# A change to a kernel

A Trainium2 kernel in raw Bass. Each change is traced through the code before it is run; then its result is given, and at the end why.

## The inputs

The reference program's inputs, by name, type and shape:

~~~text
x: float32 [16, 256, 32, 32]
L0_conv_Wp: float32 [768, 256]
L0_conv_bp: float32 [768]
L0_conv_Wo: float32 [256, 256]
L0_conv_bo: float32 [256]
L1_conv_norm_w: float32 [256]
L1_conv_norm_b: float32 [256]
L1_conv_qkv_w: float32 [768, 256]
L1_conv_proj_w: float32 [256, 256]
L1_conv_proj_b: float32 [256]
~~~

## The kernel

This version passes the check below. Parts that the changes do not touch are left out, as marked.

~~~python
import numpy as np
import concourse.bass as bass
import concourse.mybir as mybir
from contextlib import ExitStack
F32 = mybir.dt.float32
F32R = mybir.dt.float32r
ALU = mybir.AluOpType
ACT = mybir.ActivationFunctionType
AX = mybir.AxisListType
P = 128
B, C, HW = 16, 256, 32 * 32
HEADS, D = 4, 64
CC = C // P
JT = HW // P
HALF = 512
IT = HALF // P
# ... lines 17 to 19 left out
Q_SCALE = D ** -0.5
L1_SCALE = C ** -0.5
LEAD = 6
LAG = 2
PRO, BODY, LAST = "prologue", "body", "last"
LOOPS = B - 1
def heads(*hs):
    return [("H", h, c) for h in hs for c in range(2)]
L1_UNITS = [("L", 0, 1), ("L", 0, 0)]
REST_UNITS = [("H", 2, 1)] + heads(3)
NEXT_TILES = [(REST_UNITS[i // IT], i % IT) for i in range(LEAD)]
def tiles_of(units, gen):
    return [(u, it, gen) for u in units for it in range(IT)]
SCHEDULE = {
    PRO: (9 + LEAD, None,
        {0: "w0", 1: "w1", 2: "w2", 3: "K0", 4: "Q0", 5: "w3", 6: "w4", 7: "w5", 8: "Va", 9: "Vb", 14: "Q1", 16: "K1"},
# ... lines 36 to 48 stand in the diff
    units = {PRO: first_units, BODY: REST_UNITS + first_units + L1_UNITS, LAST: REST_UNITS + L1_UNITS}[kind]
    lead_in, gap, fill, stat, do = SCHEDULE[kind]
    real = tiles_of(units, 0)
    order = [None] * lead_in + real
# ... lines 53 to 62 left out
SLOTS = {k: make_slots(k) for k in (PRO, BODY, LAST)}
# ... lines 64 to 68 left out
def finished(slots, s):
    return [slots[k]["tile"][0] for k in value_slots(slots, s) if slots[k]["tile"][1] == IT - 1]
def ring_order(kind):
    out = []
    for sl in SLOTS[kind]:
# ... lines 74 to 87 stand in the diff
    u, it, _ = slots[k]["tile"]
    return [(u, 2 * it), (u, 2 * it + 1)]
def order_of(pick):
    return {k: pick(k) for k in (PRO, BODY, LAST)}
def done_fills(kind, skip=()):
# ... lines 93 to 96 left out
NO_HI = ("W0", "W1")
ORDER = {
    "ring_full": order_of(ring_order),
    "t_full": order_of(lambda k: per_slot(k, lambda sl, s: jts(sl, s) if sl[s]["tile"] else [])),
# ... lines 101 to 111 stand in the diff
    "acc_done": order_of(lambda k: per_slot(k, finished)),
    "split_hi": order_of(lambda k: tasks(k, ("x0", "x1", "y0", "y1", "VS", "O0", "O1a", "O1b", "h0", "h1"))),
    "split_lo": order_of(lambda k: tasks(k, ("x0", "x1", "y0", "y1", "O0", "O1a", "O1b", "h0", "h1"))),
    "v3_lo": order_of(lambda k: tasks(k, ("VS",))),
# ... lines 116 to 122 left out
class At:
    def __init__(self, kind, n):
        self.kind, self.n = kind, n
    def base(self, name):
        o = ORDER[name]
        if self.kind == PRO:
            return 0
        if self.kind == BODY:
            return self.n * len(o[BODY]) + len(o[PRO])
        return LOOPS * len(o[BODY]) + len(o[PRO]) - len([k for k in o[BODY] if k in NEXT_X])
    def back(self, name, key):
        before = [BODY] if self.kind == LAST else [PRO, BODY]
        found = {len(ORDER[name][k]) - ORDER[name][k].index(key) - 1 for k in before}
        assert len(found) == 1, (name, key, found)
        return found.pop()
    def of(self, name, key, previous=False):
# ... lines 139 to 145 stand in the diff
        if tile in ORDER[name][self.kind]:
            return self.of(name, tile)
        return self.of(name, (tile[0], tile[1], 1), previous=True)
    def of_unit(self, name, u):
        if (u, 0) in ORDER[name][self.kind]:
            return self.of(name, (u, 0))
        return self.of(name, (u, 1), previous=True)
    def ring_buffer(self, key):
        first = 0 if self.kind == PRO else len(ORDER["ring_full"][PRO])
        return (first + ORDER["ring_full"][self.kind].index(key)) % 2
def build_program(nc, x, Wp, bp, Wo, bo, norm_w, norm_b, qkv_w, proj_w, proj_b, out):
    x_t = x.rearrange("b (cc p) h w -> b cc p (h w)", p=P)
    out_t = out.rearrange("b (cc p) h w -> b cc p (h w)", p=P)
    ctx = ExitStack()
    with ctx:
        def sb(name, shape, dt=F32):
# ... lines 162 to 167 stand in the diff
        chan_lo = sb("chan_lo", [P, CC, HW], F32R)
        q_st = sb("q_st", [P, HEADS, HW], F32R)
# ... lines 170 to 176 stand in the diff
        og_hi = sb("og_hi", [P, CC, HW], F32R)
        og_lo = sb("og_lo", [P, CC, HW], F32R)
        v1_hi = sb("v1_hi", [P, JT, C], F32R)
        v1_lo = sb("v1_lo", [P, JT, C], F32R)
# ... lines 181 to 183 left out
        wo_lo = sb("wo_lo", [P, CC, C], F32R)
        a_hi = sb("a_hi", [P, CC, C], F32R)
        a_lo = sb("a_lo", [P, CC, C], F32R)
        b_hi = sb("b_hi", [P, CC, C], F32R)
# ... lines 188 to 199 stand in the diff
        varp = sb("varp", [P, CC])
        mhalf = sb("mhalf", [P, CC])
        rstd = sb("rstd", [P, CC])
        ga = sb("ga", [P, CC])
# ... lines 204 to 209 stand in the diff
        pj_t = probs[:, 5, 0:2 * C].rearrange("p (a c) -> p a c", c=C)
        rows = nc.dram_tensor("rden_rows", [2, HALF], F32, kind="Internal").ap()
        ring = [ctx.enter_context(nc.psum_tensor(f"ring{i}", [P, HW], F32)) for i in range(2)]
        tbank = [ctx.enter_context(nc.psum_tensor(f"tbank{i}", [P, HALF], F32)) for i in range(2)]
# ... lines 214 to 228 stand in the diff
        stored = sem("stored")
        wp_loaded, w_loaded, vec_loaded, const_made, bias_scaled = sem("wp_loaded"), sem("w_loaded"), sem("vec_loaded"), sem("const_made"), sem("bias_scaled")
        K_COPIES, Q_COPIES = 6, 3
        CHAIN = 3
        block = ctx.enter_context(nc.Block())
        def buf(unit, it):
            return unit[2] * IT + it
        def row_of(kind, u):
            if u[2] == 1:
                return rden_row[:, :]
            if u in (("H", 3, 0), ("H", 0, 0)):
# ... lines 240 to 248 stand in the diff
            return x_stage[:, :] if pair == 1 else o_f[:, 0, :]
        def stage_tasks(sl, kind, n):
            return [d for d in sl["do"] if not (final_pass(kind, n) and d in NEXT_X)]
        def attention_part(name):
            half = "ab".find(name[2:]) if name[2:] else None
            return int(name[1]), slice(0, HW) if half is None else slice(half * HALF, (half + 1) * HALF)
        def image_passes(kind, n):
            return 0 if kind == PRO else n if kind == BODY else LOOPS
# ... lines 257 to 261 left out
        def projections(kind, n):
            return 1 if kind == PRO else n + 2
        def sp_part(sp, kind, n):
# ... lines 265 to 268 left out
            def copy(dst, src, done):
                sp.dma_start(dst, src).then_inc(done, 16)
# ... lines 271 to 310 left out
            def spread_row(u, gen=0, reuse=None):
                sp.wait_ge(rden_unit, at.of("rden_unit", (u, gen)))
                row, cols = rows[u[2]].rearrange("(t p) -> p t", p=P), u[2] * IT
                sp.dma_start(row[:, 0:2], rden[:, cols:cols + 2], allow_slow_non_contiguous=True).then_inc(row_sent, 16)
                if reuse:
                    sp.wait_ge(S[reuse[0]], at.of(*reuse))
                sp.dma_start(row[:, 2:4], rden[:, cols + 2:cols + 4], allow_slow_non_contiguous=True).then_inc(row_sent, 16)
                sp.wait_ge(row_sent, 32 * at.of("rden_unit", (u, gen)))
                part = row_rows(u)
                sp.dma_start(row_of(kind, u)[part, :], rows[u[2]:u[2] + 1].to_broadcast([part.stop - part.start, HALF])
                             ).then_inc(row_back[u[2]], 16)
# ... lines 322 to 329 left out
            H21, H30, H31, H00, H01, H10, H11, H20 = REST_UNITS + heads(0, 1) + [("H", 2, 0)]
            if kind == PRO:
# ... lines 332 to 340 left out
                sp.wait_ge(split_lo, at.of("split_lo", "y0"))
# ... lines 342 to 345 left out
            elif kind == BODY:
# ... lines 347 to 354 left out
                duplicate_k(1)
                spread_row(H10, reuse=("ring_full", (H11, IT - 1, 0)))
                if another:
                    sp.wait_ge(split_lo, at.of("split_lo", "h1"))
# ... lines 359 to 378 stand in the diff
        def pe_part(pe, kind, n):
            at = At(kind, n)
            slots = SLOTS[kind]
            ring_keys = ORDER["ring_full"][kind]
            def products(dst, terms, start=True, stop=True):
                for i, (lhs, rhs) in enumerate(terms):
                    last = nc.tensor.matmul(dst, lhs, rhs, start=start and i == 0,
                                            stop=stop and i == len(terms) - 1)
                return last
            def take_ring(key):
                i = ring_keys.index(key)
                if i >= 2:
                    old, previous = ring_keys[i - 2], False
                elif kind == PRO:
                    return ring[at.ring_buffer(key)]
                else:
# ... lines 395 to 402 stand in the diff
            def scores(tile):
                (layer, h, c), it, gen = tile
                dst = take_ring(tile)
                q = slice((c * IT + it) * P, (c * IT + it + 1) * P)
                if layer == "H":
                    if c == 0 and it == 0 and h % 2 == 0:
                        pe.wait_ge(lo_done, at.of("lo_done", f"K{h // 2}"))
                        pe.wait_ge(k_dup[h // 2], projections(kind, n) * K_COPIES * 16)
                        pe.wait_ge(q_moved[h // 2], projections(kind, n) * Q_COPIES * 16)
# ... lines 412 to 415 left out
                else:
                    if tile[0] == L1_UNITS[0] and it == 0:
                        pe.wait_ge(lo_done, at.of("lo_done", "g1"))
# ... lines 419 to 423 left out
                last.then_inc(ring_full, 1)
            def by_channel(dst, w_hi, w_lo, a_h, a_l):
                for j in range(2):
                    cols = slice(j * HALF, (j + 1) * HALF)
# ... lines 428 to 437 left out
                return last
            def filler(name):
                dst = take_ring(name)
# ... lines 441 to 458 stand in the diff
                            (raw_l1[:, a, m * P:(m + 1) * P], raw_l1[:, 2 + a, :]) for a in range(2)])
                elif name == "w5":
                    pe.wait_ge(lo_done, at.of("lo_done", "w3"))
# ... lines 462 to 464 left out
                elif name[0] in "QK":
                    t, pair = "QK".index(name[0]), int(name[1])
                    if kind == PRO:
                        pe.wait_ge(lo_done, at.of("lo_done", "w1"))
                        pe.wait_ge(split_hi, at.of("split_hi", "x1"))
                        pe.wait_ge(split_lo, at.of("split_lo", "x1"))
                    elif name == "K0":
                        pe.wait_ge(split_hi, at.base("split_hi"))
                        pe.wait_ge(split_lo, at.base("split_lo"))
                    cols = slice(pair * P, (pair + 1) * P)
# ... lines 475 to 479 left out
                elif name[0] == "W":
                    pe.wait_ge(split_hi, at.of("split_hi", "O1b"))
                    pe.wait_ge(split_lo, at.of("split_lo", "O1b"))
                    cols = slice(int(name[1]) * P, (int(name[1]) + 1) * P)
                    last = by_channel(dst, [wo_hi[:, cc, cols] for cc in range(CC)],
                                      [wo_lo[:, cc, cols] for cc in range(CC)], og_hi, og_lo)
                elif name[0] == "g":
                    pe.wait_ge(split_hi, at.of("split_hi", "h1"))
                    pe.wait_ge(split_lo, at.of("split_lo", "h1"))
                    cols = slice(int(name[1]) * P, (int(name[1]) + 1) * P)
# ... lines 490 to 494 left out
                last.then_inc(ring_full, 1)
            def stat(name):
                if name == "bo":
                    pe.wait_ge(vec_loaded, 10 * 16)
                    pe.wait_ge(lo_done, at.of("lo_done", "w2"))
                    for m in range(CC):
                        last = products(acc[1][:, m:m + 1], [
                            (w[:, cc, m * P:(m + 1) * P].bitcast(F32), bias0[:, 2, cc:cc + 1])
                            for cc in range(CC) for w in (wo_hi, wo_lo)])
                    last.then_inc(stat_full, 1)
# ... lines 505 to 529 stand in the diff
                for u, jt in jts(slots, s):
                    i = ORDER["t_full"][kind].index((u, jt))
                    first, final = jt == 0, jt == JT - 1
                    if first:
                        k = order.index(u)
                        if u[0] == "L":
                            pe.wait_ge(acc_done, at.base("acc_done") + k)
                        elif kind != PRO and k < 2:
                            pe.wait_ge(acc_done, at.base("acc_done"))
                        elif k >= 2:
# ... lines 540 to 547 stand in the diff
                            pe.wait_ge(v3_lo, at.base("v3_lo"))
                        if u == L1_UNITS[0]:
                            pe.wait_ge(lo_done, at.of("lo_done", "vb"))
                    pe.wait_ge(thi_done, at.base("t_full") + i + 1)
                    hi, lo = pt_hi[:, jt % 4, :], pt_lo[:, jt % 4, :]
                    if u[0] == "H":
                        v = v_st[:, u[1], jt, :]
                        nc.tensor.matmul(acc[u[2]][:, :], v, hi, start=first, stop=False)
                        pe.wait_ge(tlo_done, at.base("t_full") + i + 1)
                        last = nc.tensor.matmul(acc[u[2]][:, :], v, lo, start=False, stop=final)
                    else:
# ... lines 559 to 562 left out
                        pe.wait_ge(tlo_done, at.base("t_full") + i + 1)
# ... lines 564 to 584 left out
        def act_part(act, kind, n):
            at = At(kind, n)
            slots = SLOTS[kind]
            def upper(dst, src, **kw):
                return nc.scalar.activation(dst, src, ACT.Identity, **kw)
            def exponent(tile):
                u, it, _ = tile
# ... lines 592 to 598 stand in the diff
                act.wait_ge(ring_full, at.of("ring_full", name))
                if name in ("w0", "w1"):
                    cc = int(name[1])
# ... lines 602 to 611 left out
                elif name[0] in "QK":
                    t, pair = "QK".index(name[0]), int(name[1])
                    dst = (q_st, k_hh)[t]
                    if kind == PRO:
                        if name == "K0":
                            act.wait_ge(vec_loaded, 10 * 16)
                            nc.scalar.activation(bias0[:, 0, :], bias0[:, 0, :], ACT.Copy,
                                                 scale=Q_SCALE).then_inc(bias_scaled, 1)
# ... lines 620 to 648 left out
            def task(name):
                if name[0] in "xy":
# ... lines 651 to 655 left out
                    upper(chan_hi[:, cc, :], stage_of(name)).then_inc(split_hi, 1)
                elif name == "VS":
                    if kind == BODY:
                        act.wait_ge(pv_done, at.of("pv_done", (("H", 3, 1), JT - 1)))
                    act.wait_ge(hi_done, at.of("hi_done", "Vb"))
                    upper(v_st[:, HEADS - 1, :, 0:D],
                          x_stage[:, 0:JT * D].rearrange("p (j d) -> p j d", d=D)).then_inc(split_hi, 1)
                elif name[0] == "O":
                    if name == "O0":
                        act.wait_ge(o_scaled, at.of("o_scaled", ("H", 1, 1)))
                        if kind == BODY:
                            act.wait_ge(ring_full, at.of("ring_full", (L1_UNITS[1], IT - 1, 0)))
                    else:
                        act.wait_ge(o_scaled, at.of("o_scaled", ("H", 3, "ab".index(name[2]))))
                    pair, cols = attention_part(name)
                    upper(og_hi[:, pair, cols], o_f[:, pair, cols]).then_inc(split_hi, 1)
                elif name in ("s0", "s1"):
                    m = int(name[1])
                    act.wait_ge(stat_taken, at.of("stat_taken", "G1"))
                    if m == 1:
                        act.wait_ge(stats_done, at.of("stats_done", "s0"))
                    nc.scalar.activation(o_f[:, 1, :], resid[:, m, :], ACT.Square, bias=ngm[:, m:m + 1],
# ... lines 678 to 687 stand in the diff
                    return
                act.wait_ge(pv_done, at.of("pv_done", (u, JT - 1)))
                if h == 0 and c == 0:
                    act.wait_ge(q_moved[0], projections(kind, n) * Q_COPIES * 16)
                if h == 2 and c == 0 and kind == BODY:
# ... lines 693 to 698 stand in the diff
                for u in [] if last_slot else done:
                    take_lower(u)
                if sl["tile"]:
                    for u, jt in jts(slots, s):
                        i = ORDER["t_full"][kind].index((u, jt))
                        act.wait_ge(t_full, at.base("t_full") + i + 1)
                        if i >= 4 or kind != PRO:
                            act.wait_ge(pv_done, at.base("t_full") + i + 1 - 4)
# ... lines 707 to 719 stand in the diff
            def lower(dst, src, hi, scale=None, bias=None):
                if scale is None and bias is None:
                    return nc.vector.tensor_tensor(dst, src, hi.bitcast(F32), ALU.subtract)
# ... lines 723 to 725 left out
            def fill_lo(name):
                src = ring[at.ring_buffer(name)]
                if name in NO_HI:
                    dve.wait_ge(ring_full, at.of("ring_full", name))
# ... lines 730 to 740 left out
                elif name == "w4":
                    last = lower(a_lo[:, :, :], src[:, 0:2 * C].rearrange("p (t c) -> p t c", t=2), a_hi[:, :, :],
                                 scale=L1_SCALE)
# ... lines 744 to 760 left out
                elif name[0] == "V":
                    half = "ab".index(name[1])
                    jt = slice(half * JT // 2, (half + 1) * JT // 2)
# ... lines 764 to 766 left out
                elif name[0] == "W":
                    m = int(name[1])
                    dve.wait_ge(resid_loaded, (image_passes(kind, n) + 1) * CC * 16)
                    last = nc.vector.scalar_tensor_tensor(resid[:, m, :], src[:, :], vecs[:, 0, m:m + 1],
# ... lines 771 to 774 left out
                else:
                    half = "ab".index(name[1])
                    jt = slice(half * JT // 2, (half + 1) * JT // 2)
# ... lines 778 to 784 stand in the diff
                elif name == "G1":
                    nc.vector.tensor_scalar(ngm[:, :], src[:, 0:CC], -1.0, None, ALU.mult).then_inc(stat_taken, 1)
                else:
                    nc.vector.tensor_scalar(varp[:, :], src[:, 0:CC], EPS, None, ALU.add).then_inc(stat_taken, 1)
            def task(name):
                if name == "VS":
# ... lines 791 to 831 stand in the diff
                for u in done if urgent else []:
                    take_result(u)
                if sl["stat"]:
                    take_stat(sl["stat"])
                if sl["tile"]:
                    for u, jt in jts(slots, s):
# ... lines 838 to 862 stand in the diff
                                   pattern=[[-GSIZE, P // GSIZE], [0, GSIZE]], channel_multiplier=1).then_inc(const_made, 1)
                pool.wait_ge(const_made, 4)
# ... lines 865 to 923 stand in the diff
            if gen == 1:
                units = [t[0] for t in (sl["tile"] for sl in SLOTS[at.kind]) if t and t[1] == 0]
                old = units[REST_UNITS.index(u) - 2]
                act.wait_ge(t_full, at.of("t_full", (old, JT - 1)))
# ... lines 928 to 930 left out
            if k >= 0:
                act.wait_ge(t_full, at.of("t_full", (units[k], JT - 1)))
            elif at.kind != PRO:
# ... lines 934 to 942 stand in the diff
            whole(sp, sp_part)
        @block.gpsimd
        def _(pool):
# ... lines 946 to 976 left out
~~~

## The check

Each version is built for the chip and then run in the instruction-level simulator with its race detector on. The run must end, and the outputs must be finite and agree with the reference within bounds. A version can fail by a data race, a semaphore race, a deadlock, NaN or inf, wrong values, a read of memory that it has not written, or a refusal by the build. The simulator fills memory that was never written with NaN and refuses most reads of bytes that still belong to an earlier tile. The race detector takes semaphore waits and drains, with what follows from them, as order. Queue order serves between TensorE's matmuls and transposes, except in the row-tile case below; on another engine it does not order a compute instruction's write after an earlier compute instruction's read, whatever the distance. It also counts as data races, when nothing orders them, two engines on one PSUM bank and 32-partition quadrant, reads included; two matmuls from different row tiles of one tiling mode into one bank and quadrant; and two Pool instructions in which different Q7 cores both read or both write the same 16 partitions, the cores being counted from each operand's start partition. A wait on an engine's compute instruction covers its earlier compute instructions. Most reads of SBUF or PSUM bytes last written under another tensor's name are refused, padding included.

## Change 1, to the kernel above

~~~diff
--- before.py
+++ after.py
@@ -36,13 +36,13 @@
         {10: "bo"},
         {0: ["x0", "x1"], 13: ["VS"], 20: ["y0"], 24: ["y1"], 33: ["O0"]}),
     BODY: (0, None,
-        {0: "K0", 1: "Q0", 7: "Va", 9: "Vb", 15: "W0", 16: "W1", 18: "Q1", 19: "K1", 22: "g0", 23: "g1", 26: "va", 30: "vb"},
-        {17: "G1", 19: "G2"},
-        {10: ["O1a"], 14: ["O1b"], 15: ["VS"], 17: ["s0"], 18: ["s1"], 19: ["m0", "h0"], 20: ["m1", "h1"], 34: ["y0"], 37: ["y1"], 38: ["O0"]}),
+        {0: "K0", 1: "Q0", 7: "Va", 9: "Vb", 16: "W0", 17: "W1", 18: "Q1", 19: "K1", 23: "g0", 24: "g1", 26: "va", 30: "vb"},
+        {18: "G1", 20: "G2"},
+        {11: ["O1a"], 14: ["VS"], 15: ["O1b"], 18: ["s0"], 19: ["s1"], 20: ["m0", "h0"], 21: ["m1", "h1"], 34: ["y0"], 37: ["y1"], 38: ["O0"]}),
     LAST: (0, (12, 14),
-        {14: "W0", 15: "W1", 18: "g0", 19: "g1", 20: "va", 22: "vb"},
-        {16: "G1", 17: "G2"},
-        {10: ["O1a"], 13: ["O1b"], 16: ["s0", "s1"], 17: ["m0", "m1", "h0", "h1"]}),
+        {15: "W0", 16: "W1", 18: "g0", 19: "g1", 20: "va", 22: "vb"},
+        {17: "G1", 18: "G2"},
+        {11: ["O1a"], 14: ["O1b"], 17: ["s0", "s1"], 18: ["m0", "m1", "h0", "h1"]}),
 }
 def make_slots(kind):
     first_units = heads(0, 1) + [("H", 2, 0)]
@@ -74,14 +74,23 @@
         out += [sl["fill"]] if sl["fill"] else []
         out += [sl["score"]] if sl["score"] else []
     return out
-def softmax_tile(kind, s):
+def softmax_tiles(kind, s):
     if s == 0:
-        return None if kind == PRO else (*NEXT_TILES[-1], 0)
-    return SLOTS[kind][s - 1]["score"]
+        return []
+    last = [SLOTS[kind][s]["score"]] if s == len(SLOTS[kind]) - 1 else []
+    return [t for t in [SLOTS[kind][s - 1]["score"]] + last if t]
+def norm_tiles(kind, s, late):
+    if late:
+        return [t for t in softmax_tiles(kind, s) if t[0][0] == "L" and t[1] == IT - 1]
+    return [t for t in softmax_tiles(kind, s - 1) if t[0][0] == "L" and t[1] != IT - 1] if s else []
+def rden_units(kind, s=None):
+    if s is None:
+        return [r for k in range(len(SLOTS[kind])) for r in rden_units(kind, k)]
+    return [(t[0], t[2]) for t in softmax_tiles(kind, s) if t[0][0] == "H" and t[1] == IT - 1]
 def softmax_order(kind):
-    return [t for t in (softmax_tile(kind, s) for s in range(len(SLOTS[kind]))) if t]
-def rden_units(kind):
-    return [(t[0], t[2]) for t in softmax_order(kind) if t[1] == IT - 1]
+    return [t for s in range(len(SLOTS[kind])) for t in softmax_tiles(kind, s)]
+def norm_order(kind):
+    return [t for s in range(len(SLOTS[kind])) for late in (False, True) for t in norm_tiles(kind, s, late)]
 def per_slot(kind, of):
     return [x for s in range(len(SLOTS[kind])) for x in of(SLOTS[kind], s)]
 def jts(slots, k):
@@ -101,11 +110,12 @@
     "pv_done": order_of(lambda k: per_slot(k, lambda sl, s: [j for v in value_slots(sl, s) for j in jts(sl, v)])),
     "max_done": order_of(softmax_order),
     "exp_done": order_of(softmax_order),
+    "rden_done": order_of(norm_order),
+    "norm_done": order_of(norm_order),
     "rden_unit": order_of(lambda k: rden_units(k)),
     "row_back0": order_of(lambda k: [r for r in rden_units(k) if r[0][2] == 0]),
     "row_back1": order_of(lambda k: [r for r in rden_units(k) if r[0][2] == 1]),
     "o_scaled": order_of(lambda k: [u for u in per_slot(k, finished) if u[0] == "H"]),
-    "part_done": order_of(lambda k: [(u, m) for u in per_slot(k, finished) if u[0] == "L" for m in range(CC)]),
     "hi_done": order_of(lambda k: done_fills(k, NO_HI)),
     "lo_done": order_of(done_fills),
     "acc_lower": order_of(lambda k: [u for u in per_slot(k, finished) if u[0] == "H"]),
@@ -139,7 +149,7 @@
         if previous:
             return self.base(name) - self.back(name, key)
         order = ORDER[name][self.kind]
-        if self.kind == BODY and isinstance(self.n, int):
+        if self.kind == BODY and isinstance(self.n, int) and self.n == LOOPS - 1:
             order = [k for k in order if k not in NEXT_X]
         return self.base(name) + order.index(key) + 1
     def of_tile(self, name, tile):
@@ -162,6 +172,9 @@
             return ctx.enter_context(nc.sbuf_tensor(name, shape, dt))
         def sem(name):
             return ctx.enter_context(nc.semaphore(name))
+        probs_at = (nc.sbuf_base + 31) // 32 * 32
+        probs = sb("probs", [P, 2 * IT, HW])
+        probs_word = nc.alloc_sbuf_tensor_at("probs_word", [P, 2 * IT, HW], F32R, offset=probs_at)
         x_stage = sb("x_stage", [P, HW])
         resid = sb("resid", [P, CC, HW])
         chan_hi = sb("chan_hi", [P, CC, HW], F32R)
@@ -170,7 +183,6 @@
         k_hh = sb("k_hh", [P, HEADS, HW], F32R)
         k_ll = sb("k_ll", [P, HEADS, HW], F32R)
         v_st = sb("v_st", [P, HEADS, JT, 2 * D], F32R)
-        probs = sb("probs", [P, 2 * IT, HW])
         pt_hi = sb("pt_hi", [P, 4, HALF], F32R)
         pt_lo = sb("pt_lo", [P, 4, HALF], F32R)
         o_f = sb("o_f", [P, CC, HW])
@@ -188,12 +200,13 @@
         b_lo = sb("b_lo", [P, CC, C], F32R)
         bias0 = sb("bias0", [P, 3, CC])
         vecs = sb("vecs", [P, 4, CC])
-        ident = sb("ident", [P, P])
         gmean = sb("gmean", [P, P])
+        ident_word = sb("ident_word", [P, P], F32R)
         negmax = sb("negmax", [P, 2 * IT])
         den = sb("den", [P, 2 * IT])
         rden = sb("rden", [P, 2 * IT])
         rden_row = sb("rden_row", [P, HALF])
+        ident = rden_row[:, 0:P]
         csum = sb("csum", [P, CC])
         ngm = sb("ngm", [P, CC])
         spread = sb("spread", [P, CC])
@@ -204,6 +217,9 @@
         gam = sb("gam", [P, CC])
         gb = sb("gb", [P, CC])
         raw_wp = probs[:, 0:2, :].rearrange("p a (b c) -> p (a b) c", c=C)
+        word_wp = probs_word[:, 0:2, :].rearrange("p a (b c) -> p (a b) c", c=C)
+        word_wo = probs_word[:, 2, 0:2 * C].rearrange("p (a c) -> p a c", c=C)
+        word_pj = probs_word[:, 2, 2 * C:4 * C].rearrange("p (a c) -> p a c", c=C)
         raw_wo = probs[:, 2, 0:2 * C].rearrange("p (a c) -> p a c", c=C)
         raw_pj = probs[:, 2, 2 * C:4 * C].rearrange("p (a c) -> p a c", c=C)
         raw_l1 = probs[:, 3:5, :].rearrange("p a (b c) -> p (a b) c", c=C)
@@ -214,15 +230,15 @@
         acc = [ctx.enter_context(nc.psum_tensor(f"acc{i}", [P, HALF], F32)) for i in range(2)]
         S = {name: sem(name) for name in ORDER}
         ring_full, t_full, pv_done = S["ring_full"], S["t_full"], S["pv_done"]
-        max_done, exp_done, rden_unit = S["max_done"], S["exp_done"], S["rden_unit"]
+        max_done, exp_done, rden_done = S["max_done"], S["exp_done"], S["rden_done"]
+        norm_done, rden_unit, o_scaled = S["norm_done"], S["rden_unit"], S["o_scaled"]
         row_back, row_sent = (S["row_back0"], S["row_back1"]), sem("row_sent")
-        o_scaled, part_done = S["o_scaled"], S["part_done"]
         hi_done, lo_done, acc_lower, acc_done = S["hi_done"], S["lo_done"], S["acc_lower"], S["acc_done"]
         split_hi, split_lo, v3_lo, h_done = S["split_hi"], S["split_lo"], S["v3_lo"], S["h_done"]
         stat_full, stat_taken = S["stat_full"], S["stat_taken"]
         stats_done, affine_done = S["stats_done"], S["affine_done"]
         thi_done, tlo_done = sem("thi_done"), sem("tlo_done")
-        chain = sem("chain")
+        chain, ident_made = sem("chain"), sem("ident_made")
         x_loaded, resid_loaded = sem("x_loaded"), sem("resid_loaded")
         k_dup = [sem("k_dup0"), sem("k_dup1")]
         q_moved = [sem("q_moved0"), sem("q_moved1")]
@@ -240,9 +256,9 @@
                 return resid[:, 0, 0:HALF] if kind == PRO else x_stage[:, HALF:HW]
             return q_st[:, 1, 0:HALF].bitcast(F32)
         def row_rows(u):
-            return slice(0, P) if u[0] == "L" else slice(D * (u[1] % 2), D * (u[1] % 2) + D)
+            return slice(D * (u[1] % 2), D * (u[1] % 2) + D)
         def final_pass(kind, n):
-            return kind == BODY and isinstance(n, int)
+            return kind == BODY and isinstance(n, int) and n == LOOPS - 1
         def stage_of(name):
             return o_f[:, 1, :] if name in ("x1", "h0") else x_stage[:, :]
         def lower_q(pair):
@@ -359,20 +375,16 @@
                     load_x(image, 0)
                 spread_row(H11, reuse=("o_scaled", H01))
                 spread_row(H20, reuse=("o_scaled", H10))
-                spread_row(L1_UNITS[0], reuse=("o_scaled", H11))
                 if another:
                     sp.wait_ge(split_lo, at.of("split_lo", "y0"))
                     load_x(image, 1)
-                spread_row(L1_UNITS[1], reuse=("o_scaled", H20))
                 store(L1_UNITS[0])
-                spread_row(H21, 1)
+                spread_row(H21, 1, reuse=("o_scaled", H11))
                 store(L1_UNITS[1])
             else:
                 spread_row(H30)
                 load_residual(B - 1)
                 spread_row(H31, reuse=("o_scaled", H21))
-                spread_row(L1_UNITS[0], reuse=("o_scaled", H31))
-                spread_row(L1_UNITS[1])
                 store(L1_UNITS[0])
                 store(L1_UNITS[1])
                 sp.wait_ge(stored, (B * 4 + 1) * 16)
@@ -395,8 +407,6 @@
                     old, previous = ORDER["ring_full"][BODY][i - 2], True
                 if isinstance(old, str):
                     pe.wait_ge(lo_done, at.of("lo_done", old))
-                elif previous and old[:2] == NEXT_TILES[-1]:
-                    pe.wait_ge(exp_done, at.of("exp_done", (*old[:2], 0)))
                 else:
                     pe.wait_ge(exp_done, at.of("exp_done", old, previous))
                 return ring[at.ring_buffer(key)]
@@ -441,18 +451,19 @@
                 if name in ("w0", "w1"):
                     if name == "w0":
                         pe.wait_ge(wp_loaded, 6 * 16)
+                        pe.wait_ge(ident_made, 1)
                         pe.wait_ge(const_made, 5)
                     cc = int(name[1])
                     for t in range(6):
-                        last = nc.tensor.transpose(dst[:, t * P:(t + 1) * P], raw_wp[:, t, cc * P:(cc + 1) * P], ident[:, :])
+                        last = nc.tensor.transpose(dst[:, t * P:(t + 1) * P].bitcast(F32R), word_wp[:, t, cc * P:(cc + 1) * P], ident_word[:, :])
                 elif name in ("w2", "w3"):
                     if name == "w2":
                         pe.wait_ge(w_loaded, 3 * 16)
-                    raw = raw_wo if name == "w2" else raw_pj
+                    raw = word_wo if name == "w2" else word_pj
                     for cc in range(CC):
                         for a in range(2):
-                            last = nc.tensor.transpose(dst[:, cc * C + a * P:cc * C + (a + 1) * P],
-                                                       raw[:, a, cc * P:(cc + 1) * P], ident[:, :])
+                            last = nc.tensor.transpose(dst[:, cc * C + a * P:cc * C + (a + 1) * P].bitcast(F32R),
+                                                       raw[:, a, cc * P:(cc + 1) * P], ident_word[:, :])
                 elif name == "w4":
                     for m in range(CC):
                         last = products(dst[:, m * C:(m + 1) * C], [
@@ -505,25 +516,26 @@
                     return
                 if name == "G1":
                     pe.wait_ge(lo_done, at.of("lo_done", "W1"))
-                    pe.wait_ge(acc_done, at.of("acc_done", ("H", 3, 1)))
+                    pe.wait_ge(acc_done, at.of("acc_done", ("H", 0, 0) if kind == BODY else ("H", 3, 0)))
                     moving = csum[:, :]
                 else:
-                    if kind == BODY:
-                        pe.wait_ge(acc_done, at.of("acc_done", ("H", 0, 0)))
                     pe.wait_ge(stats_done, at.of("stats_done", "s1"))
                     moving = spread[:, :]
-                products(acc[1 if name == "G1" else 0][:, 0:CC], [(gmean[:, :], moving)]).then_inc(stat_full, 1)
+                products(acc[0][:, 0:CC], [(gmean[:, :], moving)]).then_inc(stat_full, 1)
             def transposes(s):
                 u, it, _ = slots[s]["tile"]
                 if it == 0:
-                    pe.wait_ge(exp_done, at.of_tile("exp_done", (u, IT - 1, 0)))
+                    if u[0] == "L":
+                        pe.wait_ge(norm_done, at.of("norm_done", (u, IT - 1, 0)))
+                    else:
+                        pe.wait_ge(exp_done, at.of_tile("exp_done", (u, IT - 1, 0)))
                 for u, jt in jts(slots, s):
                     i = ORDER["t_full"][kind].index((u, jt))
                     if i >= 2 or kind != PRO:
                         pe.wait_ge(tlo_done, at.base("t_full") + i - 1)
                     for q in range(IT):
-                        last = nc.tensor.transpose(tbank[jt % 2][:, q * P:(q + 1) * P],
-                                                   probs[:, buf(u, q), jt * P:(jt + 1) * P], ident[:, :])
+                        last = nc.tensor.transpose(tbank[jt % 2][:, q * P:(q + 1) * P].bitcast(F32R),
+                                                   probs_word[:, buf(u, q), jt * P:(jt + 1) * P], ident_word[:, :])
                     last.then_inc(t_full, 1)
             def values(s):
                 order = ORDER["acc_done"][kind]
@@ -540,8 +552,8 @@
                             pe.wait_ge(acc_done, at.base("acc_done") + k - 1)
                         if u == ("H", 0, 0):
                             pe.wait_ge(lo_done, at.of("lo_done", "Vb"))
-                        if u == ("H", 0, 1):
-                            pe.wait_ge(stat_taken, at.of("stat_taken", "G1" if kind == BODY else "bo"))
+                        if u == ("H", 0, 1) and kind == PRO:
+                            pe.wait_ge(stat_taken, at.of("stat_taken", "bo"))
                         if u == ("H", 1, 0) and kind == BODY or u == L1_UNITS[0] and kind == LAST:
                             pe.wait_ge(stat_taken, at.of("stat_taken", "G2"))
                         if u == ("H", 3, 0):
@@ -592,7 +604,7 @@
                 act.wait_ge(max_done, at.of("max_done", tile))
                 free_probs(act, at, tile)
                 b = buf(u, it)
-                nc.scalar.activation(probs[:, b, :], ring[ring_of(at, tile)][:, :], ACT.Exp, bias=negmax[:, b:b + 1],
+                nc.scalar.activation(probs[:, b, :], ring[at.ring_buffer(tile)][:, :], ACT.Exp, bias=negmax[:, b:b + 1],
                                      accum_out=den[:, b:b + 1]).then_inc(exp_done, 1)
             def fill_hi(name):
                 src = ring[at.ring_buffer(name)]
@@ -678,10 +690,12 @@
                                          accum_out=spread[:, m:m + 1]).then_inc(stats_done, 1)
                 elif name in ("h0", "h1"):
                     cc = int(name[1])
-                    act.wait_ge(h_done, at.of("h_done", f"m{cc}"))
-                    if kind == BODY and cc == 0:
-                        act.wait_ge(ring_full, at.of("ring_full", "K1"))
-                    upper(chan_hi[:, cc, :], stage_of(name)).then_inc(split_hi, 1)
+                    if cc == 0:
+                        act.wait_ge(affine_done, at.of("affine_done", "affine"))
+                        if kind == BODY:
+                            act.wait_ge(ring_full, at.of("ring_full", "K1"))
+                    upper(chan_hi[:, cc, :], resid[:, cc, :], bias=gb[:, cc:cc + 1],
+                          scale=ga[:, cc:cc + 1]).then_inc(split_hi, 1)
             def take_lower(u):
                 layer, h, c = u
                 if layer == "L":
@@ -693,6 +707,9 @@
                     act.wait_ge(split_lo, at.of("split_lo", "h1"))
                 nc.scalar.activation(o_f[D * (h % 2):D * (h % 2) + D, h // 2, c * HALF:(c + 1) * HALF],
                                      acc[c][D:2 * D, :], ACT.Identity).then_inc(acc_lower, 1)
+            if kind == PRO:
+                act.wait_ge(const_made, 3)
+                upper(ident_word[:, :], ident).then_inc(ident_made, 1)
             for s, sl in enumerate(slots):
                 done = finished(slots, s)
                 last_slot = s == len(slots) - 1
@@ -707,13 +724,14 @@
                         upper(pt_hi[:, jt % 4, :], tbank[jt % 2][:, :]).then_inc(thi_done, 1)
                 for u in done if last_slot else []:
                     take_lower(u)
-                tile = softmax_tile(kind, s)
-                if tile:
+                for tile in softmax_tiles(kind, s)[:1]:
                     exponent(tile)
                 if sl["fill"] and sl["fill"] not in NO_HI:
                     fill_hi(sl["fill"])
                 for name in stage_tasks(sl, kind, n):
                     task(name)
+                for tile in softmax_tiles(kind, s)[1:]:
+                    exponent(tile)
         def dve_part(dve, kind, n):
             at = At(kind, n)
             slots = SLOTS[kind]
@@ -778,7 +796,7 @@
                     last = lower(v1_lo[:, jt, :], src[:, :].rearrange("p (j c) -> p j c", c=C), v1_hi[:, jt, :])
                 last.then_inc(lo_done, 1)
             def take_stat(name):
-                src = acc[0 if name == "G2" else 1]
+                src = acc[1 if name == "bo" else 0]
                 dve.wait_ge(stat_full, at.of("stat_full", name))
                 if name == "bo":
                     nc.vector.tensor_tensor(vecs[:, 0, :], src[:, 0:CC], vecs[:, 0, :], ALU.add).then_inc(stat_taken, 1)
@@ -791,41 +809,34 @@
                     dve.wait_ge(split_hi, at.of("split_hi", "VS"))
                     stage = x_stage[:, 0:JT * D].rearrange("p (j d) -> p j d", d=D)
                     lower(v_st[:, HEADS - 1, :, D:2 * D], stage, v_st[:, HEADS - 1, :, 0:D]).then_inc(v3_lo, 1)
-                elif name in ("m0", "m1"):
-                    cc = int(name[1])
-                    if cc == 1:
-                        if kind == BODY:
-                            dve.wait_ge(q_moved[1], projections(kind, n) * Q_COPIES * 16)
-                    else:
-                        dve.wait_ge(affine_done, at.of("affine_done", "affine"))
-                    nc.vector.tensor_scalar(stage_of(f"h{cc}"), resid[:, cc, :], ga[:, cc:cc + 1], gb[:, cc:cc + 1],
-                                            ALU.mult, ALU.add).then_inc(h_done, 1)
             def take_result(u):
                 layer, h, c = u
                 cols = slice(c * HALF, (c + 1) * HALF)
                 if layer == "H":
-                    dve.wait_ge(row_back[c], 16 * at.of_unit(f"row_back{c}", u))
                     dve.wait_ge(acc_lower, at.of("acc_lower", u))
                     rows = slice(D * (h % 2), D * (h % 2) + D)
                     o = o_f[rows, h // 2, cols]
                     nc.vector.tensor_tensor(o, acc[c][0:D, :], o, ALU.add).then_inc(acc_done, 1)
                 else:
-                    dve.wait_ge(row_back[c], 16 * at.of_unit(f"row_back{c}", u))
                     dve.wait_ge(pv_done, at.of("pv_done", (u, JT - 1)))
                     for m in range(CC):
-                        nc.vector.tensor_tensor(acc[m][:, :], acc[m][:, :], row_of(kind, u), ALU.mult).then_inc(part_done, 1)
-                    for m in range(CC):
-                        dve.wait_ge(part_done, at.of("part_done", (u, m)))
                         last = nc.vector.scalar_tensor_tensor(resid[:, m, cols], acc[m][:, :], vecs[:, 3, m:m + 1],
                                                               resid[:, m, cols], ALU.add, ALU.add)
                     last.then_inc(acc_done, 1)
+            def maximum(tile):
+                b = buf(*tile[:2])
+                dve.wait_ge(ring_full, at.of("ring_full", tile))
+                nc.vector.tensor_reduce(negmax[:, b:b + 1], ring[at.ring_buffer(tile)][:, :], axis=AX.X, op=ALU.max,
+                                        negate=True).then_inc(max_done, 1)
+            def reciprocal(tile):
+                b = buf(*tile[:2])
+                dve.wait_ge(exp_done, at.of_tile("exp_done", tile))
+                nc.vector.reciprocal(rden[:, b:b + 1], den[:, b:b + 1]).then_inc(rden_done, 1)
             for s, sl in enumerate(slots):
-                tile = softmax_tile(kind, s)
-                if tile:
-                    b = buf(*tile[:2])
-                    dve.wait_ge(ring_full, ring_value(at, tile))
-                    nc.vector.tensor_reduce(negmax[:, b:b + 1], ring[ring_of(at, tile)][:, :], axis=AX.X, op=ALU.max,
-                                            negate=True).then_inc(max_done, 1)
+                for tile in softmax_tiles(kind, s)[:1]:
+                    maximum(tile)
+                for tile in norm_tiles(kind, s, False):
+                    reciprocal(tile)
                 done = finished(slots, s)
                 urgent = s + 1 < len(slots) and any(
                     slots[v]["tile"][0][0] == "L" for v in value_slots(slots, s + 1)) or ("H", 3, 1) in done
@@ -838,25 +849,28 @@
                         i = ORDER["t_full"][kind].index((u, jt))
                         dve.wait_ge(thi_done, at.base("t_full") + i + 1)
                         lower(pt_lo[:, jt % 4, :], tbank[jt % 2][:, :], pt_hi[:, jt % 4, :]).then_inc(tlo_done, 1)
+                for tile in softmax_tiles(kind, s)[1:]:
+                    maximum(tile)
                 for u in [] if urgent else done:
                     take_result(u)
                 if sl["fill"]:
                     fill_lo(sl["fill"])
                 for name in stage_tasks(sl, kind, n):
                     task(name)
-                tile = softmax_tile(kind, s)
-                if tile and tile[1] == IT - 1:
-                    cols = slice(buf(tile[0], 0), buf(tile[0], 0) + IT)
-                    dve.wait_ge(exp_done, at.of("exp_done", tile))
+                for tile in norm_tiles(kind, s, True):
+                    reciprocal(tile)
+                for u, gen in rden_units(kind, s):
+                    cols = slice(buf(u, 0), buf(u, 0) + IT)
+                    dve.wait_ge(exp_done, at.of("exp_done", (u, IT - 1, gen)))
                     nc.vector.reciprocal(rden[:, cols], den[:, cols]).then_inc(rden_unit, 1)
         def pool_part(pool, kind, n):
             at = At(kind, n)
             slots = SLOTS[kind]
             if kind == PRO:
-                pool.memset(ident[:, :], 0.0).then_inc(const_made, 1)
+                pool.memset(ident, 0.0).then_inc(const_made, 1)
                 pool.memset(gmean[:, :], 1.0 / (GSIZE * HW)).then_inc(const_made, 1)
                 pool.wait_ge(const_made, 2)
-                pool.affine_select(out=ident[:, :], in_=ident[:, :], compare_op=ALU.not_equal, fill=1.0, base=0,
+                pool.affine_select(out=ident, in_=ident, compare_op=ALU.not_equal, fill=1.0, base=0,
                                    pattern=[[-1, P]], channel_multiplier=1).then_inc(const_made, 1)
                 g = gmean[:, :].rearrange("p (g c) -> p g c", c=GSIZE)
                 pool.affine_select(out=g, in_=g, compare_op=ALU.is_ge, fill=0.0, base=0,
@@ -865,59 +879,70 @@
                 pool.affine_select(out=g, in_=g, compare_op=ALU.is_ge, fill=0.0, base=GSIZE - 1,
                                    pattern=[[GSIZE, P // GSIZE], [0, GSIZE]], channel_multiplier=-1).then_inc(const_made, 1)
             behind = (split_lo, at.base("split_lo")) if kind != PRO else None
-            halves = False
+            halves = kind != PRO and {BODY: False, LAST: False}[kind]
+            def full_width():
+                nonlocal halves
+                if halves:
+                    pool.wait_ge(*behind)
+                halves = False
             for s, sl in enumerate(slots):
+                for tile in norm_tiles(kind, s, False) + norm_tiles(kind, s, True):
+                    full_width()
+                    b = buf(*tile[:2])
+                    pool.wait_ge(rden_done, at.of("rden_done", tile))
+                    pool.tensor_tensor(probs[:, b, :], probs[:, b, :], rden[:, b:b + 1].to_broadcast([P, HW]), ALU.mult).then_inc(norm_done, 1)
+                    behind = (norm_done, at.of("norm_done", tile))
+                if sl["stat"] == "G2":
+                    steps = [(rstd, varp, mhalf, ALU.pow), (ga, rstd, vecs[:, 1, :], ALU.mult),
+                             (gam, ngm, ga, ALU.mult), (gb, vecs[:, 2, :], gam, ALU.add)]
+                    full_width()
+                    pool.wait_ge(stat_taken, at.of("stat_taken", "G2"))
+                    for i, (dst, a, b, op) in enumerate(steps):
+                        if i:
+                            pool.wait_ge(chain, image_passes(kind, n) * CHAIN + i)
+                        pool.tensor_tensor(dst[:, :], a[:, :], b[:, :], op).then_inc(
+                            chain if i < CHAIN else affine_done, 1)
+                    behind = (affine_done, at.of("affine_done", "affine"))
+                for name in stage_tasks(sl, kind, n):
+                    if name in ("m0", "m1"):
+                        cc = int(name[1])
+                        full_width()
+                        if cc == 0:
+                            pool.wait_ge(affine_done, at.of("affine_done", "affine"))
+                        elif kind == BODY:
+                            pool.wait_ge(q_moved[1], projections(kind, n) * Q_COPIES * 16)
+                        pool.tensor_scalar(stage_of(f"h{cc}"), resid[:, cc, :], ga[:, cc:cc + 1], gb[:, cc:cc + 1],
+                                           ALU.mult, ALU.add).then_inc(h_done, 1)
+                        behind = (h_done, at.of("h_done", name))
+                    elif name[0] in "xyOh":
+                        if name[0] == "O":
+                            cc, cols = attention_part(name)
+                            hi, lo, src = og_hi, og_lo, o_f[:, cc, cols]
+                        else:
+                            cc, cols = int(name[1]), slice(0, HW)
+                            hi, lo, src = chan_hi, chan_lo, stage_of(name)
+                        full_width()
+                        pool.wait_ge(split_hi, at.of("split_hi", name))
+                        if name[0] == "h":
+                            pool.wait_ge(h_done, at.of("h_done", f"m{cc}"))
+                        pool.tensor_tensor(lo[:, cc, cols], src, hi[:, cc, cols].bitcast(F32),
+                                           ALU.subtract).then_inc(split_lo, 1)
+                        behind = (split_lo, at.of("split_lo", name))
                 for u in finished(slots, s):
                     if u[0] == "H":
                         part = row_rows(u)
                         o = o_f[part, u[1] // 2, u[2] * HALF:(u[2] + 1) * HALF]
                         if behind:
                             pool.wait_ge(*behind)
-                        if kind != PRO and s < 6:
-                            pool.wait_ge(o_scaled, at.base("o_scaled"))
+                        pool.wait_ge(row_back[u[2]], 16 * at.of_unit(f"row_back{u[2]}", u))
                         pool.wait_ge(acc_done, at.of("acc_done", u))
                         pool.tensor_tensor(o, o, row_of(kind, u)[part, :], ALU.mult).then_inc(o_scaled, 1)
                         behind, halves = (o_scaled, at.of("o_scaled", u)), True
-                if sl["stat"] == "G2":
-                    steps = [(rstd, varp, mhalf, ALU.pow), (ga, rstd, vecs[:, 1, :], ALU.mult),
-                             (gam, ngm, ga, ALU.mult), (gb, vecs[:, 2, :], gam, ALU.add)]
-                    if halves:
-                        pool.wait_ge(*behind)
-                    pool.wait_ge(stat_taken, at.of("stat_taken", "G2"))
-                    behind, halves = (affine_done, at.of("affine_done", "affine")), False
-                    for i, (dst, a, b, op) in enumerate(steps):
-                        if i:
-                            pool.wait_ge(chain, image_passes(kind, n) * CHAIN + i)
-                        pool.tensor_tensor(dst[:, :], a[:, :], b[:, :], op).then_inc(
-                            chain if i < CHAIN else affine_done, 1)
-                for name in stage_tasks(sl, kind, n):
-                    if name[0] in "xyOh":
-                        if name[0] == "O":
-                            cc, cols = attention_part(name)
-                            hi, lo, src = og_hi, og_lo, o_f[:, cc, cols]
-                        else:
-                            cc, cols = int(name[1]), slice(0, HW)
-                            hi, lo, src = chan_hi, chan_lo, stage_of(name)
-                        if halves:
-                            pool.wait_ge(*behind)
-                        pool.wait_ge(split_hi, at.of("split_hi", name))
-                        behind, halves = (split_lo, at.of("split_lo", name)), False
-                        pool.tensor_tensor(lo[:, cc, cols], src, hi[:, cc, cols].bitcast(F32),
-                                           ALU.subtract).then_inc(split_lo, 1)
         def ring_back(at, key):
             before = [BODY] if at.kind == LAST else [PRO, BODY]
             found = {len(ORDER["ring_full"][k]) - ORDER["ring_full"][k].index(key) - 1
                      for k in before if key in ORDER["ring_full"][k]}
             return min(found)
-        def ring_value(at, tile):
-            if tile in ORDER["ring_full"][at.kind]:
-                return at.of("ring_full", tile)
-            return at.of("ring_full", (tile[0], tile[1], 1), previous=True)
-        def ring_of(at, tile):
-            if tile in ORDER["ring_full"][at.kind]:
-                return at.ring_buffer(tile)
-            first = 0 if at.kind == PRO else len(ORDER["ring_full"][PRO])
-            return (first - 1 - at.back("ring_full", (tile[0], tile[1], 1))) % 2
         def free_probs(act, at, tile):
             done = ORDER["t_full"][at.kind]
             u, it, gen = tile
@@ -934,9 +959,8 @@
                 act.wait_ge(t_full, at.base("t_full") + (k + 1) * JT)
         def whole(engine, part):
             part(engine, PRO, 0)
-            with engine.Fori(0, LOOPS - 1) as n:
+            for n in range(LOOPS):
                 part(engine, BODY, n)
-            part(engine, BODY, LOOPS - 1)
             part(engine, LAST, B - 1)
         @block.sync
         def _(sp):
~~~

### Trace

1. The diff, hunk by hunk.
- SCHEDULE: fills, stats and tasks move by about one slot.
- `softmax_tiles` now also takes a kind's last score in its own last slot. `norm_tiles`, `norm_order` and a per-slot `rden_units` appear.
- ORDER gains `rden_done` and `norm_done` and loses `part_done`.
- `At.of` and `final_pass` test `self.n == LOOPS - 1`, since `whole` now unrolls the loop.
- SBUF: `probs` moves to the front; `probs_word` (F32R) is placed at the same offset; `ident_word` replaces `ident`, which becomes a view of `rden_row`.
- `word_wp`, `word_wo` and `word_pj` are views of `probs_word`.
- SP: L rows are no longer spread.
- PE: transposes read the word views and `ident_word`; G1 moves to `acc[0]`; `take_ring` loses a branch.
- ACT: writes `ident_word`; h0/h1 read `resid` directly with `ga` and `gb`.
- DVE: m0/m1 leave; L results lose their row multiply; `reciprocal` per L tile arrives.
- Pool: normalises L probabilities, does m0/m1, waits on `row_back`.

2. Schedule and counts. BODY has 3 + 5 + 2 = 10 units, 40 tiles. For n=0 `base` is len(PRO); for n=7 it adds 7·len(BODY); for n=14 the filter on NEXT_X applies, as `final_pass` is true there only. `self.n == LOOPS - 1` matches 14 = 15 − 1, and the LAST base subtracts the NEXT_X entries once. The unrolled loop and the counts agree.

3. Does the removed branch in `take_ring` leave a key unfound? `exp_done.of(old, previous)` calls `back` with a generation-1 tile. PRO and BODY now both end with the NEXT_TILES entry taken in the last slot, so the last key has distance 0 in both and the one before it has distance 1. The assertion of one distance holds.

4. Can the extra last-slot tile hang? DVE issues `maximum` for the second tile after `pt_lo`, ACT issues `exponent` for it after its tasks, and `max_done` and `exp_done` both follow `softmax_order`: previous score, then last score. No printed wait in that slot points forward. The PE order within a slot is left out, and nothing printed contradicts this.

5. Stat banks. G1 writes `acc[0]` after `acc_done` of H(0,0) in BODY, or H(3,0) in LAST. The next unit in `acc[0]` is H(1,0) or the first L unit, each of which waits `stat_taken` G2. G2 follows s1, which follows s0, which waits G1 taken. H(0,1) uses `acc[1]`, so the dropped wait on G1 there does no harm. `take_stat` uses `acc[1]` for "bo" only, matching its writer. This closes.

6. The new Pool work. `tensor_tensor(probs[:, b, :], probs[:, b, :], rden...)` has SBUF operands only, legal for Pool. It waits `rden_done` for its tile, and DVE's reciprocal waits `exp_done`, so the exponent is covered. PE waits `norm_done` of tile 3 of the unit before transposing an L unit; Pool's earlier tiles come before it and a wait covers earlier instructions. m0/m1 wait `affine_done`, and the low half waits both `split_hi` and `h_done`. Half-width and full-width Pool instructions are kept apart by `full_width` and, ahead of each half-width one, by the wait on `behind`. The scaling of H results moved its `row_back` wait to Pool, in front of the multiply that reads the row.

7. The identity. Pool writes `ident` (bytes of `rden_row`) by memset and `affine_select`, its third `const_made` increment. ACT waits 3, then writes `ident_word` under its own name and increments `ident_made`; PE waits 1. ACT reads `ident` under `rden_row`, the name Pool wrote it under. The first row spread into `rden_row` needs an `rden_unit`, long after. So `ident_word` is sound: an F32R tensor written by ACT in F32R.

8. The other transpose operand. The declarations are `probs = sb("probs", ...)` and `probs_word = nc.alloc_sbuf_tensor_at("probs_word", [P, 2 * IT, HW], F32R, offset=probs_at)`. With `probs_at` rounded up to 32 from `nc.sbuf_base` just before `probs` is allocated, both tensors cover the same 8 × 1024 × 4 = 32768 bytes per partition. This is not a bitcast: it is a second tensor with its own name. Who writes those bytes as `probs_word`? Every printed writer names `probs`: the exponent writes `probs[:, b, :]`, and Pool's normalisation writes `probs[:, b, :]`. `raw_wp`, `raw_wo` and `raw_pj` remain views of `probs`. No hunk changes the weight loads, which are in lines left out and unchanged; they therefore cannot name the new word views.

9. First read. In the prologue, slot 0 has fill "w0". PE waits `wp_loaded` 6·16 = 96, `ident_made` 1 and `const_made` 5, then issues `nc.tensor.transpose(dst[...].bitcast(F32R), word_wp[:, 0, 0:128], ident_word[:, :])`. Those 128 words were last written by the loads under `probs`, and are read under `probs_word`. The check states that most reads of bytes last written under another tensor's name are refused. Does a semaphore close it? No: the order is right and the name is still another's. Could a write under `probs_word` come between? None is printed. w1, w2 and w3 repeat it, and so does each softmax transpose: unit H(0,0), tile 0 reads `probs_word[:, buf(u, q), 0:128]` after ACT wrote `probs`.

10. Could the build object first? The transposes have 4-byte F32R in, out and identity, with PSUM output of 128 columns per transpose and the same banks as before; the Trainium skill's PSUM page allows a transpose to write its input dtype. Whether the builder refuses an overlapping placement or unrounded F32R is not shown, so it stays a lesser possibility. Space: `ident` goes and `ident_word` comes at 512 bytes each, and the overlay is placed at an existing offset; growth is nil if the placement does not bump the allocator.

11. Weighing. Counts, stat banks, Pool ordering and the identity close. The reads of `probs_word` do not: they happen on every schedule, starting with PE's first transpose, before any softmax or image result. The forecast is a refused read of bytes belonging to another tensor, with a build refusal of the overlay as the next candidate.

Verdict before the run: it reads memory that it has not written, or goes out of bounds (chance of passing: 12 in 100).

### Result

The version failed with a data race.

~~~text
RaceCondition: Single-core race (core 0)
WRITE(rden) without proper synchronization with prior op READ(rden) that updates row_sent to 112, but this WRITE only waited on row_sent >= 96. The prior op is SDMA packets on HWDGE queue of SP (qSPDynamicHW) engines 0,1,2,3,4,5,6,7,8,9,10,11,12,13,14,15 (#50 on engine 0).
Prior Instruction I-121 :  SP DMACopy wait:S[rden_unit]>=4 out=[dt.float32@rden_rows_set+512:[[1, 128], [128, 2], [1, 1]]] in=[dt.float32@rden_set+4:[[8, 128], [1, 2], [1, 1]]] queue=qSPDynamicHW mode=Copy oob_is_err=True cce_op=AluOpType.bypass single_packet=False ant_dge_precooked=True  update:S[row_sent]+=16
Current Instruction I-9964 : DVE Reciprocal wait:S[exp_done]>=24 out=[dt.float32@rden_set+4:[[8, 128], [1, 4]]] in=[dt.float32@den_set+4:[[8, 128], [1, 4]]]  update:S[rden_unit]++1
~~~

## Trying a fix

The current op is DVE's reciprocal over `rden` columns 4 to 7, `exp_done` 24: unit H21, generation 1, the sixth H unit of the prologue. The prior op is SP's first column DMA for `rden_unit` 4, H11, which brings `row_sent` to 3·32 + 16 = 112. DVE's waits reach only 96. Before the change `take_result(H11)`, one slot earlier, waited `row_back[1]`, which follows both sends; the change moved that wait to Pool, and nothing carries it back to DVE. Restoring it beside Pool's wait covers every H unit, and also orders SP's next increment of `row_back` through `rden_unit`. The new L reciprocals have the same slip one slot earlier: in the body, L(0,1) tile 0 is reciprocated in slot 28 and H11 is taken in slot 29; likewise L(0,0) and H20, slots 32 and 33. They need `row_sent` directly.

~~~diff
--- before.py
+++ after.py
@@ -814,4 +814,5 @@
                 cols = slice(c * HALF, (c + 1) * HALF)
                 if layer == "H":
+                    dve.wait_ge(row_back[c], 16 * at.of_unit(f"row_back{c}", u))
                     dve.wait_ge(acc_lower, at.of("acc_lower", u))
                     rows = slice(D * (h % 2), D * (h % 2) + D)
@@ -831,4 +832,8 @@
             def reciprocal(tile):
                 b = buf(*tile[:2])
+                if tile[1] == 0:
+                    c = tile[0][2]
+                    old = ("H", 3 if kind == LAST else 2 - c, c)
+                    dve.wait_ge(row_sent, 32 * at.of("rden_unit", (old, 0)))
                 dve.wait_ge(exp_done, at.of_tile("exp_done", tile))
                 nc.vector.reciprocal(rden[:, b:b + 1], den[:, b:b + 1]).then_inc(rden_done, 1)
~~~

H reciprocals again follow the row of the unit two before, and L reciprocals wait for both column DMAs of the last H unit in their columns: H11 and H20 in the body, H31 and H30 in the last part. Those rows need only `o_scaled` of H01, H10 or H21, scaled slots earlier, so no cycle shows. A left-out wait in `load_residual` could still block, and the `probs_word` reads or another moved Pool order may fail next. Chance of passing: 62 in 100.

The patched version deadlocked.

~~~text
DeadlockException: Deadlock detected!
simulate(): machine quiescent with 15 timeline(s) still parked — deadlock:
  Core 0: ACT waits for PE, PE waits for ACT.
  Core 0: ACT is stuck at I-9701 (Activation, kernel.py:601): ring_full (Sem100) is 826 and must be >= 827. PE I-35742 (Matmult, kernel.py:397) would add 1, but comes 12 instructions after I-35730, where PE is stuck; 1
~~~

### A second try, on top of the first

The race is gone; the run now reaches a deadlock that it hid. The message is cut. `ring_full` holds 38 keys in the prologue and 52 in each of 15 bodies, so LAST starts at 818 and 827 is its ninth key. The gap (12, 14) likely puts the first L score in slot 20; then the nine are six scores, W0, W1, g0, and g0 is the key. ACT's stuck line is the call inside `upper`. In slot 18 ACT runs `fill_hi("g0")` before its tasks, while PE's g0 waits `split_hi` of h1, now a task of that same slot. The change moved h0 and h1 from 17 to 18 and left g0 at 18; in the body g0 stands two slots behind h1. The tasks cannot go back, since G2 is in slot 18, so g0, g1 and va each have to move one slot later.

~~~diff
--- before.py
+++ after.py
@@ -41,5 +41,5 @@
         {11: ["O1a"], 14: ["VS"], 15: ["O1b"], 18: ["s0"], 19: ["s1"], 20: ["m0", "h0"], 21: ["m1", "h1"], 34: ["y0"], 37: ["y1"], 38: ["O0"]}),
     LAST: (0, (12, 14),
-        {15: "W0", 16: "W1", 18: "g0", 19: "g1", 20: "va", 22: "vb"},
+        {15: "W0", 16: "W1", 19: "g0", 20: "g1", 21: "va", 22: "vb"},
         {17: "G1", 18: "G2"},
         {11: ["O1a"], 14: ["O1b"], 17: ["s0", "s1"], 18: ["m0", "m1", "h0", "h1"]}),
~~~

ACT now writes h0 and h1 in slot 18 and meets g0 in slot 19. The fill order is kept, and buffers and counts are derived from the schedule. The first L score waits `lo_done` of g1; in slot 20 it comes after that fill, which closes only if the gap is read rightly. The score in slot 21 waits `exp_done` of the one before, which ACT handles ahead of va. All bodies ran, so what remains is mostly a fault in LAST or in the values. Chance of passing: 77 in 100.

The patched version passed the check.

The run confirms that both faults are gone (not run on a chip). The patch cures them but orders more than needed: `take_result` again holds DVE's add behind `row_back`, though the add does not read the row. A `row_sent` wait before the H reciprocal would order the reuse of the `rden` columns; whether the increments of `row_back` would then still be in order was not tried. "Those rows need only `o_scaled`" is false: where another image follows, H11's spread also comes after the wait on `split_lo` of h1. "The row of the unit two before" does not hold for H21 in a body or for H30 after a body: the unit two before each is an L unit, which has no row now, and the rows that DVE has waited for are those of H11 and H20. The slots and the gap were guesses at left-out lines.

## Why change 1 failed

The rule comes from the first message and from the Trainium skill's DMA page: a write over a DMA's source is ordered after its read by the full completion semaphore. The deleted `row_back` wait protected these `rden` columns before the change, because the row is sent back only after both column reads; a wait on Pool does not hold DVE.

A late read on a chip could send H(2,1)'s reciprocals out as H(1,1)'s; not run.

The second fault's rule: an engine must not wait for a fill ahead of its own task that the fill's producer waits for. Before the change LAST had h0 and h1 in slot 17, in front of g0 in slot 18.

The trace in hindsight. Step 6 went wrong. It recorded that the H scaling "moved its `row_back` wait to Pool, in front of the multiply that reads the row", and assumed the wait had protected only that row. Listing what DVE does after the deleted wait would have reached `nc.vector.reciprocal(rden[:, cols], den[:, cols])`. Units of equal `u[2]` share columns with `sp.dma_start(row[:, 0:2], rden[:, cols:cols + 2], ...)`, and `exp_done`, the wait printed directly in front of the write, does not cover that read. The new `reciprocal(tile)` has the same gap by the printed lines, though no run reported it; step 6 checked only its input.

Steps 9 and 11 are false as a forecast. From the names that step 8 lists correctly, they held the `probs_word` reads to be refused on every schedule. No run reported such a refusal, and the patched version passed with `probs_word` unchanged, so that is not a fault in this check. Why the overlay is accepted is not printed. Step 10's build refusal did not occur either.

Steps 1 and 2 also passed over the second fault, which the second run showed. Step 1's "fills, stats and tasks move by about one slot" is not true of LAST, where g0, g1, va and vb stayed in place while the stats and tasks moved. Comparing LAST's fills with its tasks slot by slot, in ACT's order of `fill_hi(sl["fill"])` before `task(name)`, would have found it before any run.

To carry over. When a wait moves from one engine to another, list every later write on the engine that lost it, and check whether a DMA may still be reading those bytes: here the wait for the returned row also guarded the reuse of the `rden` columns the row was sent from.
